# A change to a kernel

A Trainium2 kernel in raw Bass. Each change is traced through the code before it is run; then its result is given, and at the end why.

## The inputs

The reference program's inputs, by name, type and shape:

~~~text
x: float32 [64, 64, 256]
ctx_1024: float32 [64, 256, 256]
mask_BxS2_bf1: bool [64, 256]
L0_xattn_Wq: float32 [256, 256]
L0_xattn_bq: float32 [256]
L0_xattn_Wk: float32 [256, 256]
L0_xattn_bk: float32 [256]
L0_xattn_Wv: float32 [256, 256]
L0_xattn_bv: float32 [256]
L0_xattn_Wo: float32 [256, 256]
L0_xattn_bo: float32 [256]
L0_attn_w_qkv: float32 [256, 768]
L0_attn_proj_matrix: float32 [16, 16, 64]
L0_attn_w_out: float32 [256, 256]
L0_attn_b_out: float32 [256]
L0_ffn_ln1_w: float32 [256]
L0_ffn_c_attn_w: float32 [256, 768]
L0_ffn_c_proj_w: float32 [256, 256]
L0_ffn_ln2_w: float32 [256]
L0_ffn_router_w: float32 [256, 8]
L0_ffn_w1: float32 [256, 4096]
L0_ffn_w2: float32 [4096, 256]
~~~

## The kernel

This version passes the check below. Parts that the changes do not touch are left out, as marked.

~~~python
from contextlib import ExitStack
import concourse.bass as bass
from concourse import mybir
import numpy as np
F32 = mybir.dt.float32
U32 = mybir.dt.uint32
BF16 = mybir.dt.bfloat16
U8 = mybir.dt.uint8
ALU = mybir.AluOpType
ACT = mybir.ActivationFunctionType
AX = mybir.AxisListType
P = 128
B, SQ, D = 64, 64, 256
SK = 256
NH, HD = 16, 16
C = D // P
NP_ = NH // 2
FEAT = 64
E, FF = 8, 512
FB = FF // P
TILES = B * SQ // P
SLOTS = 2
ITERS = TILES // SLOTS
TOP = 2
ROWS = TOP * B * SQ
BLOCKS = ROWS // P + E
XW = D + 4
# ... lines 28 to 49 stand in the diff
             + ["var3", "xn3", "kB", "vB", "s3A", "m3A", "d3A", "s3B", "m3B", "d3B", "sumA", "sumB", "r3", "o3", "x3"]
             + ["var4", "xn4", "lg", "top", "ix", "ixf", "oh", "dl", "gate", "rk", "meta"])
POOL_STEPS = ["rs1", "xb1", "rs2", "xb2", "rs0", "rs3", "rs4", "sum", "copy", "sent"]
EPE_STEPS = ["xT", "up", "hT", "down"]
# ... lines 54 to 62 stand in the diff
             ("kpB", "dve", "kpB"), ("qpA", "dve", "qpA"), ("qpB", "dve", "qpB"), ("kvA", "act", "kv"),
             ("kvB", "dve", "kv"), ("aoA", "dve", "ao"), ("aoB", "dve", "ao"), ("aT2", "act", "aT2"),
             ("w2", "dve", "x2")]
# ... lines 66 to 71 stand in the diff
    def __init__(self, name, sems, steps):
# ... lines 73 to 75 left out
    def tick(self, u, name):
        assert self.steps[self.at[u] % len(self.steps)] == name, (name, self.steps[self.at[u] % len(self.steps)])
        self.at[u] += 1
        return self.sems[u], 1
    def done(self, u, name, i, bank=None):
        count = self.steps.index(name)
        if bank is not None and engine_that_reads(bank) == self.name:
            count = max(count, freed_at(bank, self.steps))
        return self.sems[u], i * len(self.steps) + self.credits[u] + count + 1
    def done_before(self, u, name, i):
        return self.sems[u], i * len(self.steps) + self.credits[u] - len(self.steps) + self.steps.index(name) + 1
# ... lines 87 to 93 left out
def build(nc, x, ctxT, mask, wq, bq, wk, bk, wv, bv, wo, bo, wqkv, proj, wout, bout, ln1, wattn, wproj, ln2,
          router, w1, w2, ident_d, hmask_d, causal_d, iota_d, before_d, earlier_d, row_d, dst_d, sorted_d, base_d, result_d, out):
    with ExitStack() as ctx:
        def sb(name, shape, dt=F32):
            return ctx.enter_context(nc.sbuf_tensor(name, shape, dt))
        def per_slot(name, shape, dt=F32):
            return [sb(f"{name}_{u}", shape, dt) for u in range(SLOTS)]
# ... lines 101 to 107 stand in the diff
        Wqkv, Wattn = (sb(n, [P, C, 3 * D]) for n in ("Wqkv", "Wattn"))
        Wout, Wproj = (sb(n, [P, C, D]) for n in ("Wout", "Wproj"))
        PB = sb("PB", [P, C, 8 * FEAT])
        Wr = sb("Wr", [P, C, E])
        before = sb("before", [P, P], BF16)
        ones_b = sb("ones_b", [P, P], BF16)
        earlier = sb("earlier", [P, E, E])
        W1 = sb("W1", [P, C, E * FF])
        W2 = sb("W2", [P, E * FB, D])
        bqT, bkT, bvT, ln1T, ln2T = (sb(n, [P, C]) for n in ("bqT", "bkT", "bvT", "ln1T", "ln2T"))
        bo_b, bout_b = (sb(n, [P, D]) for n in ("bo_b", "bout_b"))
        mhalf = sb("mhalf", [P, 1])
        x_in = per_slot("x_in", [P, D])
        ctxs = per_slot("ctxs", [P, C, 2, SK])
        mraw = per_slot("mraw", [P, 2, SK], U8)
        madd = per_slot("madd", [P, 2, SK])
# ... lines 124 to 130 left out
        qs = per_slot("qs", [P, C, P])
        qB = per_slot("qB", [P, 4, C, 2, 2, SQ])
        kT = per_slot("kT", [P, C, 2, SK])
# ... lines 134 to 141 stand in the diff
        at = xn
        qk = [pb[u][2][:, :, :].rearrange("p b (c t) -> p (b c) t", t=P) for u in range(SLOTS)]
        VW = NP_ * 34 + 30
        v2 = per_slot("v2", [P, 2, VW])
        kvb = per_slot("kvb", [P, 2, VW])
        kB = per_slot("kB", [P, C, 2, 8, SQ])
# ... lines 148 to 154 stand in the diff
        sc = [pb[u][0][:, 1, :] for u in range(SLOTS)]
        pos = per_slot("pos", [P, TOP], U32)
        dst = per_slot("dst", [P, TOP])
        used = sb("used", [P, E])
        first = sb("first", [P, E])
# ... lines 160 to 164 left out
        pbf = [[pb[u][r][:, :, :].rearrange("p a b -> p (a b)") for r in range(3)] for u in range(SLOTS)]
        ring = [[ctx.enter_context(nc.psum_tensor(f"ring{r}_{u}", [P, 512], F32)) for r in range(RING)]
# ... lines 167 to 175 left out
        ye = [(x_in[u], xres[u])[h] for u, h in VS]
        where = [sb(f"where_{v}", [P, 1], U32) for v in range(ESLOTS)]
        yd = [half_of(kT[u][:, :, :, :].rearrange("p a b c -> p (a b c)"), h, TOP * D) for u, h in VS]
# ... lines 179 to 185 stand in the diff
        block_loaded = [sem(f"block_loaded{v}") for v in range(ESLOTS)]
        result_sent = [sem(f"result_sent{v}") for v in range(ESLOTS)]
        tile_loaded = [sem(f"tile_loaded{v}") for v in range(ESLOTS)]
        first_added = [sem(f"first_added{v}") for v in range(ESLOTS)]
        second_added = [sem(f"second_added{v}") for v in range(ESLOTS)]
        out_stored = [sem(f"out_stored{v}") for v in range(ESLOTS)]
# ... lines 192 to 197 left out
        zeroed = sem("zeroed")
        ones_set = sem("ones_set")
        x_loaded = [sem(f"x_loaded{u}") for u in range(SLOTS)]
        ctx_loaded = [sem(f"ctx_loaded{u}") for u in range(SLOTS)]
        mask_loaded = [sem(f"mask_loaded{u}") for u in range(SLOTS)]
# ... lines 203 to 207 left out
        pe_ = Progress("pe", [sem(f"pe_steps{u}") for u in range(SLOTS)], PE_STEPS)
        act_ = Progress("act", [sem(f"act_steps{u}") for u in range(SLOTS)], ACT_STEPS)
        dve_ = Progress("dve", [sem(f"dve_steps{u}") for u in range(SLOTS)], DVE_STEPS)
        pool_ = Progress("pool", [sem(f"pool_steps{u}") for u in range(SLOTS)], POOL_STEPS)
        engine_of = {"act": act_, "dve": dve_}
        def bank(u, name):
            return ring[u][GROUP_AT[name] % RING]
        def reader_of(name):
            return engine_of[engine_that_reads(name)]
        def bank_free(u, name, i):
            engine = reader_of(name)
            return engine.sems[u], i * len(engine.steps) + engine.credits[u] + freed_at(name, engine.steps) + 1
        CHAIN = 10 + 21
        ITERS_WRITTEN = 2
        def in_turn(engine, half):
            half(0, 0, None, None)
            with engine.Fori(0, ITERS - 1) as i:
                half(1, i, 0, i)
                half(0, i + 1, 1, i)
# ... lines 227 to 286 stand in the diff
                for v in range(ESLOTS):
                    sp.wait_ge(*edve_.done_before(v, "y", i))
                    sp.sem_inc(sp_wait_taken, 1)
                    sp.dma_start(xs[v], sorted_d[bass.ds((i * ESLOTS + v) * P, P), :]).then_inc(block_loaded[v], 16)
            for v in range(ESLOTS):
                sp.wait_ge(*epool_.done(v, "sent", BLOCKS // ESLOTS - 1))
# ... lines 293 to 303 left out
        def _(pool):
# ... lines 305 to 319 left out
            for u in range(SLOTS):
                for b in range(2):
                    ones = v2[u][SQ * b:SQ * b + SQ, b, 0:NP_ * 34].rearrange("p (h w) -> p h w", w=17)[:, :, 16:17]
                    pool.memset(ones, 1.0).then_inc(zeroed, 1)
            for u in range(SLOTS):
# ... lines 325 to 331 stand in the diff
            def add_bias(u, i, n, src, bias):
                pool.tensor_tensor(xres[u][:, :], src[u][:, :], bias[:, :], ALU.add).then_inc(*pool_.tick(u, f"xb{n}"))
            def add_blocks(u, i):
                pool.tensor_tensor(xb[u][:, 0:D], xb[u][:, 0:D], xa[u][:, :], ALU.add).then_inc(*pool_.tick(u, "sum"))
# ... lines 336 to 349 left out
            def half(f, fi, s, si):
                def first(step, *args):
                    if f is not None:
                        step(f, fi, *args)
                def second(step, *args):
                    if s is not None:
                        step(s, si, *args)
# ... lines 357 to 362 left out
                first(rstd, 2)
# ... lines 364 to 369 stand in the diff
                    pool.wait_ge(*edve_.done(v, "y", i))
                    pool.sem_inc(pool_wait_taken, 1)
                    pool.indirect_dma_start(result_d, bass.IndirectOffsetOnAxis(ap=where[v][:, 0:1], axis=0), ye[v][:, :], None,
# ... lines 373 to 382 left out
        def _(pe):
            for u in range(SLOTS):
# ... lines 385 to 391 stand in the diff
                pe.wait_ge(*engine.done(u, step, i, bank=name))
                if reader_of(name) is not engine:
                    pe.wait_ge(*bank_free(u, name, i))
# ... lines 395 to 397 left out
            def features(u, name, col, w, w0, rhs, n):
                for c in range(C):
                    m = pe.matmul(bank(u, name)[:, col:col + n], w[:, c, w0:w0 + P], rhs(c),
                                  start=c == 0, stop=c == C - 1)
                return m
            def project_out(u, i, name, w, step, engine):
                pe.wait_ge(*engine.done(u, step, i, bank=name))
                if reader_of(name) is not engine:
                    pe.wait_ge(*bank_free(u, name, i))
# ... lines 407 to 428 stand in the diff
                pe.wait_ge(*act_.done(u, "xT1", i, bank="q1"))
                if reader_of("q1") is not act_:
                    pe.wait_ge(*bank_free(u, "q1", i))
# ... lines 432 to 578 left out
            def a_pair(u, i, p):
                if p + 2 < NP_:
                    a_scores(u, i, p + 2)
# ... lines 582 to 587 stand in the diff
                        step(f, fi, *args)
# ... lines 589 to 597 stand in the diff
                first(a_q)
# ... lines 599 to 614 left out
                second(c_pv)
# ... lines 616 to 622 stand in the diff
                second(d_route)
# ... lines 624 to 626 left out
            pe.wait_ge(experts_in, 32)
            with pe.Fori(0, BLOCKS // ESLOTS) as i:
# ... lines 629 to 664 left out
                e3 = e_up(3)
# ... lines 666 to 672 left out
        def _(act):
            for u in range(SLOTS):
                act.sem_inc(act_.sems[u], act_.credits[u])
                act.sem_inc(stored[u], 16)
# ... lines 677 to 683 stand in the diff
                src = bank(u, name)
                if scale is None:
                    a = act.activation(dst[:, :, :].rearrange("p c t -> p (c t)"), src[:, 0:C * P], ACT.Copy)
                else:
# ... lines 688 to 703 stand in the diff
                act.wait_ge(*pe_.done(u, "q1", i))
                for c in range(C):
                    a = act.activation(qs[u][:, c, :], bank(u, "q1")[:, c * P:(c + 1) * P], ACT.Identity,
                                       bias=bqT[:, c:c + 1])
                a.then_inc(*act_.tick(u, "q1"))
                act.wait_ge(*act_.done(u, "q1", i))
# ... lines 710 to 716 stand in the diff
            def b_out_t(u, i):
# ... lines 718 to 722 left out
            def d_x_t(u, i):
                copy_out(u, i, "xT4", xT[u], ln2T)
            def d_store(u, i):
                act.wait_ge(*dve_.done(u, "gate", i))
# ... lines 727 to 737 stand in the diff
                act.activation(pT[u][p % 2][:, :, :].rearrange("p a b -> p (a b)"), bank(u, f"pT{p}")[:, :],
                               ACT.Copy).then_inc(*act_.tick(u, f"pT{p}"))
# ... lines 740 to 750 left out
            def b_kv(u, i):
                act.wait_ge(*pe_.done(u, "kvA", i))
                src = bank(u, "kvA")[:, :].rearrange("p (j b w) -> p b j w", j=4, b=2)
                dst = kvb[u][:, :, 0:4 * 34].rearrange("p b (j w) -> p b j w", w=34)
# ... lines 755 to 758 left out
            def c_q(u, i):
                act.wait_ge(*pe_.done(u, "qk3", i))
                act.activation(qk[u][:, :, :].rearrange("p c t -> p (c t)"), bank(u, "qk3")[:, :],
                               ACT.Copy).then_inc(*act_.tick(u, "qk3"))
                act.wait_ge(*act_.done(u, "qk3", i))
# ... lines 764 to 775 stand in the diff
                    act.activation(pT[u][n][:, :, :].rearrange("p a b -> p (a b)"), bank(u, name)[:, :],
                                   ACT.Copy).then_inc(*act_.tick(u, name))
# ... lines 778 to 783 stand in the diff
                        step(f, fi, *args)
# ... lines 785 to 798 stand in the diff
                first(a_exp, 2)
# ... lines 800 to 812 left out
                first(a_exp, 7)
# ... lines 814 to 819 stand in the diff
                first(b_qk)
# ... lines 821 to 846 left out
        def _(dve):
            for u in range(SLOTS):
                dve.sem_inc(dve_.sems[u], dve_.credits[u])
                if u:
# ... lines 851 to 857 stand in the diff
            def link(u, i, ins):
                ins.then_inc(chain_links[u], 1)
                chained[u] += 1
                dve.wait_ge(chain_links[u], i * CHAIN + u * 3 * CHAIN + (chained[u] - 1) % CHAIN + 1)
# ... lines 862 to 867 left out
            def normalize(u, i, n, src, dst=xn):
                dve.wait_ge(*pool_.done(u, f"rs{n}", i))
                dve.tensor_scalar(dst[u][:, 0:D], src[:, 0:D], mv[u][:, 0:1], mv[u][:, 3:4], ALU.subtract,
                                  ALU.mult).then_inc(*dve_.tick(u, f"xn{n}"))
            def a_stats(u, i):
                dve.wait_ge(x_loaded[u], (i + 1) * 16)
                stats(u, i, 1, x_in[u])
# ... lines 875 to 888 stand in the diff
                dve.sem_inc(wait_taken, 1)
# ... lines 890 to 900 stand in the diff
                dve.wait_ge(*dve_.done(u, f"ri{p}", i))
# ... lines 902 to 937 left out
            def b_kv(u, i):
                dve.wait_ge(*pe_.done(u, "kvB", i))
                src = bank(u, "kvB")[:, :].rearrange("p (j b w) -> p b j w", j=4, b=2)
                dst = kvb[u][:, :, 4 * 34:8 * 34].rearrange("p b (j w) -> p b j w", w=34)
# ... lines 942 to 988 left out
            def c_keys(u, i):
                dve.wait_ge(*act_.done(u, "qk3", i))
# ... lines 991 to 997 stand in the diff
                src = bank(u, "v3")[:, :].rearrange("p (b j h d) -> p b j h d", b=2, j=NP_, h=2)
                dst = vB[u][:, :, 0:D].rearrange("p b (j h d) -> p b j h d", j=NP_, h=2)
# ... lines 1000 to 1003 left out
            def heads(ap):
                return ap.rearrange("p (h k) -> p h k", k=SQ)
            def c_max(u, i):
                for n, half in enumerate("AB"):
                    dve.wait_ge(*pe_.done(u, f"s3{half}", i))
                    dve.tensor_tensor(heads(pbf[u][n]), heads(bank(u, f"s3{half}")[:, :]),
# ... lines 1010 to 1020 stand in the diff
                    dve.wait_ge(*act_.done(u, f"e3{half}", i))
                    dve.tensor_reduce(su[u][:, 8 * n:8 * n + 8], heads(pbf[u][n]), AX.X,
                                      ALU.add).then_inc(*dve_.tick(u, f"sum{half}"))
                dve.wait_ge(*dve_.done(u, "sumB", i))
                dve.reciprocal(ri[u][:, :], su[u][:, :]).then_inc(*dve_.tick(u, "r3"))
# ... lines 1026 to 1038 left out
            def d_top(u, i):
                g = gt[u]
                dve.wait_ge(*pe_.done(u, "rt", i))
                dve.tensor_copy(g[:, 0:8], bank(u, "rt")[:, 0:E]).then_inc(*dve_.tick(u, "lg"))
                dve.wait_ge(*dve_.done(u, "lg", i))
                dve.sem_inc(wait_taken, 1)
                dve.max(g[:, 8:16], g[:, 0:8]).then_inc(*dve_.tick(u, "top"))
                dve.wait_ge(*dve_.done(u, "top", i))
                dve.sem_inc(wait_taken, 1)
                dve.max_index(gix[u][:, :], g[:, 8:16], g[:, 0:8]).then_inc(*dve_.tick(u, "ix"))
# ... lines 1049 to 1059 stand in the diff
                dve.wait_ge(*act_.done(u, "eg", i))
                link(u, i, dve.tensor_scalar(g[:, 33:34], g[:, 32:33], 1.0, None, ALU.add))
                link(u, i, dve.reciprocal(xb[u][:, D:D + 1], g[:, 33:34]))
                dve.tensor_tensor(xb[u][:, D + 1:D + 2], xb[u][:, D:D + 1], g[:, 32:33],
                                  ALU.mult).then_inc(*dve_.tick(u, "gate"))
            def d_place(u, i):
                s, r = sc[u], rk[u]
                end, over, over2, new, skip, ahead = (s[:, n * E:(n + 1) * E] for n in range(6))
                at_, hop = s[:, 48:64], s[:, 64:80]
# ... lines 1069 to 1071 left out
                dve.tensor_copy(r[:, :], bank(u, "rk")[:, 0:2 * TOP * E]).then_inc(*dve_.tick(u, "rk"))
# ... lines 1073 to 1087 left out
                dve.tensor_tensor(hop[:, 0:E], over, ahead, ALU.mult)
                link(u, i, dve.scalar_tensor_tensor(out=used[:, :], in0=new, scalar=-float(P), in1=end, op0=ALU.mult, op1=ALU.add))
                dve.tensor_reduce(hop[:, E:E + 1], new, AX.X, ALU.add)
# ... lines 1091 to 1097 stand in the diff
                dve.wait_ge(*pool_.done(u, "copy", i))
                for k in range(TOP):
                    last = xr[u][k][:, D:XW].bitcast(U32)
# ... lines 1101 to 1106 left out
            def half(f, fi, s, si):
                def first(step, *args):
                    if f is not None:
                        step(f, fi, *args)
                def second(step, *args):
                    if s is not None:
                        step(s, si, *args)
# ... lines 1114 to 1149 left out
                second(d_top)
# ... lines 1151 to 1156 stand in the diff
                def e_hT(v):
# ... lines 1158 to 1182 left out
_INS = ["x", "ctx_1024", "mask_BxS2_bf1", "L0_xattn_Wq", "L0_xattn_bq", "L0_xattn_Wk", "L0_xattn_bk", "L0_xattn_Wv",
# ... lines 1184 to 1186 left out
def kernel(**inputs):
    import concourse.bacc as bacc
    from concourse.bass_utils import run_bass_kernel_spmd
    arrays = {n: np.ascontiguousarray(inputs[n]) for n in _INS}
    arrays["x"] = arrays["x"].reshape(B * SQ, D)
# ... lines 1192 to 1199 stand in the diff
    empty = np.zeros((P, XW), np.uint32)
    empty[:, D + 1] = NOWHERE
    arrays["empty_row"] = empty.view(np.float32)
# ... lines 1203 to 1212 left out
~~~

## The check

Each version is built for the chip and then run in the instruction-level simulator with its race detector on. The run must end, and the outputs must be finite and agree with the reference within bounds. A version can fail by a data race, a semaphore race, a deadlock, NaN or inf, wrong values, a read of memory that it has not written, or a refusal by the build. The simulator fills memory that was never written with NaN and refuses most reads of bytes that still belong to an earlier tile.

## Change 1, to the kernel above

~~~diff
--- before.py
+++ after.py
@@ -28,22 +28,24 @@
 NOWHERE = 1 << 20
 ESLOTS = 4
 SCALE = float(HD) ** -0.5
+assert SCALE == 0.25
 EPS = 1e-5
-NEG = -3.4e38
+MASKED = 3.4e38
 RING = 3
-PE_STEPS = (["k1a", "k1b", "v1a", "v1b", "xT1", "q1", "s0", "s1"]
+NEXT = ["k1a", "k1b", "v1a", "v1b"]
+PE_STEPS = (["xT1", "q1", "s0", "s1"]
             + [n for p in range(NP_) for n in (([f"s{p + 2}"] if p + 2 < NP_ else []) + [f"pT{p}"] + ([f"pv{p - 1}"] if p else []))]
             + [f"pv{NP_ - 1}", "w1"]
             + ["xT2", "qk2", "v2", "kpA", "kpB", "qpA", "qpB", "kvA", "kvB", "aoA", "aoB", "aT2", "w2"]
             + ["xT3", "qk3", "v3", "s3A", "s3B", "pT3A", "pT3B", "o3A", "o3B", "aT3", "w3"]
-            + ["xT4", "rt", "rk"])
-ACT_STEPS = (["k1a", "k1b", "v1a", "v1b", "xT1", "q1", "qB", "exp0"] + [n for p in range(NP_) for n in (([f"exp{p + 1}"] if p + 1 < NP_ else []) + [f"pT{p}"])]
+            + NEXT + ["xT4", "rt", "rk"])
+ACT_STEPS = (["xT1", "q1", "qB", "exp0"] + [n for p in range(NP_) for n in (([f"exp{p + 1}"] if p + 1 < NP_ else []) + [f"pT{p}"])]
              + ["xT2", "qk2", "ekA", "ekB", "eqA", "eqB", "kv", "aT2"]
              + ["xT3", "qk3", "kB", "e3A", "e3B", "pT3A", "pT3B", "aT3"]
-             + ["xT4", "eg"])
-DVE_STEPS = (["var1", "xn1", "madd", "qB", "max0", "nb0", "max1", "nb1"]
+             + NEXT + ["xT4", "eg"])
+DVE_STEPS = (["var1", "xn1", "madd", "qB", "min0", "min1"]
              + [n for p in range(NP_) for n in ([f"ri{p}", f"nrm{p}"]
-                                                + ([f"max{p + 2}", f"nb{p + 2}"] if p + 2 < NP_ else []))]
+                                                + ([f"min{p + 2}"] if p + 2 < NP_ else []))]
              + ["o1a", "o1", "x1"]
              + ["var2", "xn2", "v2", "tkA", "kpA", "tkB", "kpB", "tqA", "qpA", "tqB", "qpB", "kv",
                 "den", "rden", "ao", "x2", "var0", "h0"]
@@ -54,9 +56,8 @@
 EACT_STEPS = ["xT", "gelu"]
 EDVE_STEPS = ["hT", "y"]
 EPOOL_STEPS = ["sent"]
-GROUPS = ([("k1a", "act", "k1a"), ("k1b", "act", "k1b"), ("v1a", "act", "v1a"), ("v1b", "act", "v1b"),
-           ("xT1", "act", "xT1"), ("q1", "act", "q1"), ("s0", "dve", "max0"), ("s1", "dve", "max1")]
-          + [n for p in range(NP_) for n in (([(f"s{p + 2}", "dve", f"max{p + 2}")] if p + 2 < NP_ else [])
+GROUPS = ([("xT1", "act", "xT1"), ("q1", "act", "q1"), ("s0", "dve", "min0"), ("s1", "dve", "min1")]
+          + [n for p in range(NP_) for n in (([(f"s{p + 2}", "dve", f"min{p + 2}")] if p + 2 < NP_ else [])
                                              + [(f"pT{p}", "act", f"pT{p}")])]
           + [("w1", "dve", "x1")]
           + [("xT2", "act", "xT2"), ("qk2", "act", "qk2"), ("v2", "dve", "v2"), ("kpA", "dve", "kpA"),
@@ -66,6 +67,7 @@
           + [("xT3", "act", "xT3"), ("qk3", "act", "qk3"), ("v3", "dve", "vB"), ("s3A", "dve", "s3A"),
              ("s3B", "dve", "s3B"), ("pT3A", "act", "pT3A"), ("pT3B", "act", "pT3B"), ("o3A", "dve", "o3"),
              ("o3B", "dve", "o3"), ("aT3", "act", "aT3"), ("w3", "dve", "x3")]
+          + [(name, "act", name) for name in NEXT]
           + [("xT4", "act", "xT4"), ("rt", "dve", "lg"), ("rk", "dve", "rk")])
 GROUP_AT = {name: n for n, (name, _, _) in enumerate(GROUPS)}
 class Progress:
@@ -101,7 +103,7 @@
         def sem(name):
             return ctx.enter_context(nc.semaphore(name))
         ident = sb("ident", [P, P])
-        hmask = sb("hmask", [P, 2])
+        hmask = sb("hmask", [P, 4])
         causal = sb("causal", [P, SQ])
         iota8 = sb("iota8", [P, E])
         Wq, Wk, Wv, Wo = (sb(n, [P, C, D]) for n in ("Wq", "Wk", "Wv", "Wo"))
@@ -134,8 +136,7 @@
         vS = per_slot("vS", [P, 2, 2, D])
         pb = [[sb(f"pb{r}_{u}", [P, 2, SK]) for r in range(3)] for u in range(SLOTS)]
         pT = [[sb(f"pT{r}_{u}", [P, 4, P]) for r in range(2)] for u in range(SLOTS)]
-        mx = per_slot("mx", [P, 2 * NP_])
-        nb = per_slot("nb", [P, 2 * NP_])
+        mn = per_slot("mn", [P, 2 * NP_])
         su = per_slot("su", [P, 2 * NP_])
         ri = per_slot("ri", [P, 2 * NP_])
         aT = qs
@@ -148,7 +149,6 @@
         vB = per_slot("vB", [P, 2, D + 32])
         gt = per_slot("gt", [P, 64])
         gix = per_slot("gix", [P, 8], U32)
-        oh = per_slot("oh", [P, TOP * E])
         ohb = per_slot("ohb", [P, TOP * E], BF16)
         rk = per_slot("rk", [P, 2 * TOP * E])
         cum8 = [pb[u][0][:, 0, 0:E * E].rearrange("p (a b) -> p a b", a=E) for u in range(SLOTS)]
@@ -179,7 +179,10 @@
         bd = [half_of(vS[u][:, :, :, :].rearrange("p a b c -> p (a b c)"), h, XW) for u, h in VS]
         banks = [b for u in range(SLOTS) for b in ring[u] + [psO[u]]]
         ebank = [banks[2 * v:2 * v + 2] for v in range(ESLOTS)]
+        first_weights_in = sem("first_weights_in")
         weights_in = sem("weights_in")
+        first_made = [sem(f"first_made{u}") for u in range(SLOTS)]
+        first_kept = [sem(f"first_kept{u}") for u in range(SLOTS)]
         experts_in = sem("experts_in")
         rows_cleared = sem("rows_cleared")
         rows_sent = [sem(f"rows_sent{u}") for u in range(SLOTS)]
@@ -227,60 +230,65 @@
             half(1, ITERS - 1, 0, ITERS - 1)
             half(None, None, 1, ITERS - 1)
         block = ctx.enter_context(nc.Block())
-        loads = [
-            (ident[:, :], ident_d), (hmask[:, :], hmask_d), (causal[:, :], causal_d),
-            (iota8[:, :], iota_d), (before[:, :], before_d), (earlier[:, :, :], earlier_d),
-            *((dst[u][:, :], dst_d[u]) for u in range(SLOTS)),
-            (Wq[:, :, :], wq.rearrange("(c p) n -> p c n", p=P)),
-            (bqT[:, :], bq.rearrange("(c p) -> p c", p=P)),
+        first_loads = [
+            (ident[:, :], ident_d),
             (Wk[:, :, :], wk.rearrange("(c p) n -> p c n", p=P)),
             (bkT[:, :], bk.rearrange("(c p) -> p c", p=P)),
             (Wv[:, :, :], wv.rearrange("(c p) n -> p c n", p=P)),
+            (bo_b[:, :], bo.rearrange("(o n) -> o n", o=1).to_broadcast([P, D])),
+            (Wq[:, :, :], wq.rearrange("(c p) n -> p c n", p=P)),
+            (bqT[:, :], bq.rearrange("(c p) -> p c", p=P)),
+            (hmask[:, :], hmask_d),
             (bvT[:, :], bv.rearrange("(c p) -> p c", p=P)),
-            (bo_b[:, :], bo.rearrange("(o n) -> o n", o=1).to_broadcast([P, D])),
+            (bout_b[:, :], bout.rearrange("(o n) -> o n", o=1).to_broadcast([P, D])),
+        ]
+        loads = [
             (Wo[:, :, :], wo.rearrange("(c p) n -> p c n", p=P)),
             (Wqkv[:, :, :], wqkv.rearrange("(c p) n -> p c n", p=P)),
             (Wout[:, :, :], wout.rearrange("(c p) n -> p c n", p=P)),
-            (bout_b[:, :], bout.rearrange("(o n) -> o n", o=1).to_broadcast([P, D])),
             (ln1T[:, :], ln1.rearrange("(c p) -> p c", p=P)),
             (Wattn[:, :, :], wattn.rearrange("(c p) n -> p c n", p=P)),
             (Wproj[:, :, :], wproj.rearrange("(c p) n -> p c n", p=P)),
+            (causal[:, :], causal_d), (iota8[:, :], iota_d), (before[:, :], before_d), (earlier[:, :, :], earlier_d),
+            *((dst[u][:, :], dst_d[u]) for u in range(SLOTS)),
             (ln2T[:, :], ln2.rearrange("(c p) -> p c", p=P)),
             (Wr[:, :, :], router.rearrange("(c p) n -> p c n", p=P)),
         ]
+        NF = len(first_loads)
         NW = len(loads) + NH
         @block.sync
         def _(sp):
             with nc.allow_non_contiguous_dma(reason="biases laid along partitions, once"):
-                for dst, src in loads:
-                    sp.dma_start(dst, src).then_inc(weights_in, 16)
-            sp.wait_ge(zeroed, 1)
-            for h in range(NH):
-                r = HD * (h % 8)
-                sp.dma_start(PB[r:r + HD, h // 8, FEAT * (h % 8):FEAT * (h % 8) + FEAT], proj[h]).then_inc(weights_in, 16)
-            sp.wait_ge(weights_in, 16 * NW)
-            sp.dma_start(sorted_d.rearrange("(s p) n -> s p n", p=P),
-                         row_d.unsqueeze(0).to_broadcast([BLOCKS, P, XW])).then_inc(rows_cleared, 16)
-            sp.dma_start(W1[:, :, :], w1.rearrange("(c p) n -> p c n", p=P)).then_inc(experts_in, 16)
-            sp.dma_start(W2[:, :, :], w2.rearrange("(f p) n -> p f n", p=P)).then_inc(experts_in, 16)
-            with sp.Fori(0, ITERS) as i:
+                for dst_, src in first_loads:
+                    sp.dma_start(dst_, src).then_inc(first_weights_in, 16)
+            def load_x(u, t):
+                sp.dma_start(x_in[u][:, :], x[bass.ds((t * SLOTS + u) * P, P), :]).then_inc(x_loaded[u], 16)
+            def load_mask(u, t):
+                sp.dma_start(mraw[u][:, :, :], mask[bass.ds((t * SLOTS + u) * 2, 2), :].rearrange("(o b) k -> o b k", o=1)
+                             .to_broadcast([P, 2, SK])).then_inc(mask_loaded[u], 16)
+            def load_context(u, t):
+                for b in range(2):
+                    sp.dma_start(ctxs[u][:, :, b, :], ctxT[bass.ds(((t * SLOTS + u) * 2 + b) * D, D), :]
+                                 .rearrange("(c p) k -> p c k", p=P)).then_inc(ctx_loaded[u], 16)
+            for u in range(SLOTS):
+                load_context(u, 0)
+                load_x(u, 0)
+                load_mask(u, 0)
+            for u in range(SLOTS):
+                sp.wait_ge(first_made[u], len(NEXT))
+            with sp.Fori(0, ITERS - 1) as i:
                 for u in range(SLOTS):
-                    sp.wait_ge(*dve_.done_before(u, "xn1", i))
+                    sp.wait_ge(*dve_.done(u, "xn1", i))
                     sp.sem_inc(sp_wait_taken, 1)
-                    sp.wait_ge(*pool_.done_before(u, "xb1", i))
+                    sp.wait_ge(*pool_.done(u, "xb1", i))
                     sp.sem_inc(sp_wait_taken, 1)
-                    sp.dma_start(x_in[u][:, :], x[bass.ds((i * SLOTS + u) * P, P), :]).then_inc(x_loaded[u], 16)
-                    sp.wait_ge(*dve_.done_before(u, "madd", i))
+                    load_x(u, i + 1)
+                    sp.wait_ge(*dve_.done(u, "madd", i))
                     sp.sem_inc(sp_wait_taken, 1)
-                    sp.dma_start(mraw[u][:, :, :],
-                                 mask[bass.ds((i * SLOTS + u) * 2, 2), :].rearrange("(o b) k -> o b k", o=1)
-                                 .to_broadcast([P, 2, SK])).then_inc(mask_loaded[u], 16)
+                    load_mask(u, i + 1)
                     sp.wait_ge(*pe_.done_before(u, "v1b", i))
                     sp.sem_inc(sp_wait_taken, 1)
-                    for b in range(2):
-                        sp.dma_start(ctxs[u][:, :, b, :],
-                                     ctxT[bass.ds(((i * SLOTS + u) * 2 + b) * D, D), :]
-                                     .rearrange("(c p) k -> p c k", p=P)).then_inc(ctx_loaded[u], 16)
+                    load_context(u, i + 1)
             for u in range(SLOTS):
                 sp.wait_ge(*pool_.done(u, "sent", ITERS - 1))
             with sp.Fori(0, BLOCKS // ESLOTS) as i:
@@ -325,7 +333,7 @@
                 pool.sem_inc(pool_.sems[u], pool_.credits[u])
             for v in range(ESLOTS):
                 pool.sem_inc(epool_.sems[v], epool_.credits[v])
-            pool.wait_ge(weights_in, 16 * NW)
+            pool.wait_ge(first_weights_in, 16 * NF)
             def rstd(u, i, n):
                 pool.wait_ge(*dve_.done(u, f"var{n}", i))
                 pool.tensor_tensor(mv[u][:, 3:4], mv[u][:, 2:3], mhalf[:, :], ALU.pow).then_inc(*pool_.tick(u, f"rs{n}"))
@@ -364,6 +372,8 @@
                 first(add_bias, 2, xa, bout_b)
                 second(copy_rows)
                 second(sort_rows)
+                if s is None:
+                    pool.wait_ge(weights_in, 16 * NW)
             in_turn(pool, half)
             with pool.Fori(0, BLOCKS // ESLOTS) as i:
                 def send(v):
@@ -385,7 +395,7 @@
                 pe.sem_inc(pe_.sems[u], pe_.credits[u])
             for v in range(ESLOTS):
                 pe.sem_inc(epe_.sems[v], epe_.credits[v])
-            pe.wait_ge(weights_in, 16 * NW)
+            pe.wait_ge(first_weights_in, 16 * NF)
             pe.wait_ge(state_set, SLOTS + 4)
             pe.wait_ge(zeroed, 1 + 4 * SLOTS + 2 * SLOTS)
             def transpose_x(u, i, name, source, step, engine=dve_):
@@ -407,22 +417,27 @@
                 for c in range(C):
                     m = pe.matmul(bank(u, name)[:, 0:D], aT[u][:, c, :], w[:, c, :], start=c == 0, stop=c == C - 1)
                 m.then_inc(*pe_.tick(u, name))
-            def a_keys(u, i):
-                pe.wait_ge(ctx_loaded[u], (i + 1) * 32)
-                for c2, name in enumerate(("k1a", "k1b")):
-                    pe.wait_ge(*bank_free(u, name, i))
-                    m = features(u, name, 0, Wk, c2 * P,
-                                 lambda c: ctxs[u][:, c, :, :].rearrange("p b k -> p (b k)"), 2 * SK)
-                    m.then_inc(*pe_.tick(u, name))
-            def a_values(u, i):
-                for b, name in enumerate(("v1a", "v1b")):
-                    pe.wait_ge(*bank_free(u, name, i))
-                    for kh in range(2):
-                        for c in range(C):
-                            m = pe.matmul(bank(u, name)[:, kh * D:(kh + 1) * D],
-                                          ctxs[u][:, c, b, kh * P:(kh + 1) * P], Wv[:, c, :],
-                                          start=c == 0, stop=c == C - 1)
-                    m.then_inc(*pe_.tick(u, name))
+            def project_context(u, n, psum):
+                if n < C:
+                    for c in range(C):
+                        m = pe.matmul(psum[:, :], Wk[:, c, n * P:(n + 1) * P], ctxs[u][:, c, :, :].rearrange("p b k -> p (b k)"),
+                                      start=c == 0, stop=c == C - 1)
+                    return m
+                for kh in range(2):
+                    for c in range(C):
+                        m = pe.matmul(psum[:, kh * D:(kh + 1) * D], ctxs[u][:, c, n - C, kh * P:(kh + 1) * P], Wv[:, c, :],
+                                      start=c == 0, stop=c == C - 1)
+                return m
+            def next_context(u, i, *parts):
+                if isinstance(i, int) and i == ITERS - 1:
+                    pe.wait_ge(*pe_.done(u, "w3", i))
+                    for n in parts:
+                        pe.sem_inc(*pe_.tick(u, NEXT[n]))
+                    return
+                pe.wait_ge(ctx_loaded[u], (i + 2) * 32)
+                for n in parts:
+                    pe.wait_ge(*bank_free(u, NEXT[n], i))
+                    project_context(u, n, bank(u, NEXT[n])).then_inc(*pe_.tick(u, NEXT[n]))
             def a_x_t(u, i):
                 transpose_x(u, i, "xT1", xn[u], "xn1")
             def a_q(u, i):
@@ -582,6 +597,14 @@
                 a_probs_t(u, i, p)
                 if p:
                     a_pv(u, i, p - 1)
+            for u in range(SLOTS):
+                pe.wait_ge(ctx_loaded[u], 32)
+                for n in range(len(NEXT)):
+                    if n >= RING:
+                        pe.wait_ge(first_kept[u], n - RING + 1)
+                    project_context(u, n, ring[u][n % RING]).then_inc(first_made[u], 1)
+            for u in range(SLOTS):
+                pe.wait_ge(first_kept[u], len(NEXT))
             def half(f, fi, s, si):
                 def first(step, *args):
                     if f is not None:
@@ -589,9 +612,7 @@
                 def second(step, *args):
                     if s is not None:
                         step(s, si, *args)
-                first(a_keys)
                 second(b_keys)
-                first(a_values)
                 second(b_queries)
                 first(a_x_t)
                 second(b_kv)
@@ -616,7 +637,11 @@
                 second(c_out_t)
                 first(a_pair, 7)
                 second(c_project)
+                second(next_context, 0, 1)
+                second(next_context, 2, 3)
                 first(a_pv, 7)
+                if s is None:
+                    pe.wait_ge(weights_in, 16 * NW)
                 first(a_project)
                 second(d_x_t)
                 first(b_x_t)
@@ -677,7 +702,14 @@
             for v in range(ESLOTS):
                 act.sem_inc(eact_.sems[v], eact_.credits[v])
                 act.sem_inc(out_stored[v], 16)
-            act.wait_ge(weights_in, 16 * NW)
+            with nc.allow_non_contiguous_dma(reason="layer norms' weights laid along partitions, once"):
+                for dst_, src in loads:
+                    act.dma_start(dst_, src).then_inc(weights_in, 16)
+            act.wait_ge(zeroed, 1)
+            for h in range(NH):
+                r = HD * (h % 8)
+                act.dma_start(PB[r:r + HD, h // 8, FEAT * (h % 8):FEAT * (h % 8) + FEAT], proj[h]).then_inc(weights_in, 16)
+            act.wait_ge(first_weights_in, 16 * NF)
             act.wait_ge(zeroed, 1 + 4 * SLOTS + 2 * SLOTS)
             def copy_out(u, i, name, dst, scale=None):
                 act.wait_ge(*pe_.done(u, name, i))
@@ -688,16 +720,20 @@
                     for c in range(C):
                         a = act.activation(dst[:, c, :], src[:, c * P:(c + 1) * P], ACT.Copy, scale=scale[:, c:c + 1])
                 a.then_inc(*act_.tick(u, name))
-            def a_keys(u, i):
-                for c, name in enumerate(("k1a", "k1b")):
-                    act.wait_ge(*pe_.done(u, name, i))
-                    act.activation(kT[u][:, c, :, :].rearrange("p b k -> p (b k)"), bank(u, name)[:, :], ACT.Identity,
-                                   bias=bkT[:, c:c + 1]).then_inc(*act_.tick(u, name))
-            def a_values(u, i):
-                for b, name in enumerate(("v1a", "v1b")):
-                    act.wait_ge(*pe_.done(u, name, i))
-                    act.activation(vS[u][:, b, :, :].rearrange("p k n -> p (k n)"), bank(u, name)[:, :],
-                                   ACT.Copy).then_inc(*act_.tick(u, name))
+            def keep_context(u, n, psum):
+                if n < C:
+                    return act.activation(kT[u][:, n, :, :].rearrange("p b k -> p (b k)"), psum[:, :], ACT.Identity,
+                                          bias=bkT[:, n:n + 1])
+                return act.activation(vS[u][:, n - C, :, :].rearrange("p k n -> p (k n)"), psum[:, :], ACT.Copy)
+            def next_context(u, i, *parts):
+                if isinstance(i, int) and i == ITERS - 1:
+                    act.wait_ge(*act_.done(u, "aT3", i))
+                    for n in parts:
+                        act.sem_inc(*act_.tick(u, NEXT[n]))
+                    return
+                for n in parts:
+                    act.wait_ge(*pe_.done(u, NEXT[n], i))
+                    keep_context(u, n, bank(u, NEXT[n])).then_inc(*act_.tick(u, NEXT[n]))
             def a_x_t(u, i):
                 copy_out(u, i, "xT1", xT[u])
             def a_q(u, i):
@@ -710,7 +746,7 @@
                 for j in range(4):
                     r = slice(32 * j, 32 * j + 32)
                     a = act.activation(qB[u][r, j, :, :, 1, :].rearrange("p c b q -> p (c b) q"),
-                                       qs[u][r, :, :].rearrange("p c (b q) -> p (c b) q", b=2), ACT.Copy, scale=hmask[r, 1:2])
+                                       qs[u][r, :, :].rearrange("p c (b q) -> p (c b) q", b=2), ACT.Copy, scale=hmask[r, 3:4])
                 a.then_inc(*act_.tick(u, "qB"))
             def b_x_t(u, i):
                 copy_out(u, i, "xT2", xT[u])
@@ -727,11 +763,11 @@
                 act.wait_ge(*pool_.done(u, "sum", i))
                 act.dma_start(base_d[bass.ds((i * SLOTS + u) * P, P), :], xb[u][:, :]).then_inc(stored[u], 16)
             def a_exp(u, i, p):
-                act.wait_ge(*dve_.done(u, f"nb{p}", i))
+                act.wait_ge(*dve_.done(u, f"min{p}", i))
                 for b in range(2):
                     n = 2 * p + b
-                    a = act.activation(pb[u][p % 3][:, b, :], pb[u][p % 3][:, b, :], ACT.Exp, bias=nb[u][:, n:n + 1],
-                                       scale=SCALE, accum_out=su[u][:, n:n + 1])
+                    a = act.activation(pb[u][p % 3][:, b, :], pb[u][p % 3][:, b, :], ACT.Exp, bias=mn[u][:, n:n + 1],
+                                       scale=-1.0, accum_out=su[u][:, n:n + 1])
                 a.then_inc(*act_.tick(u, f"exp{p}"))
             def a_pt(u, i, p):
                 act.wait_ge(*pe_.done(u, f"pT{p}", i))
@@ -764,12 +800,12 @@
                 for j in range(4):
                     r = slice(32 * j, 32 * j + 32)
                     a = act.activation(kB[u][r, :, :, 2 * j + 1, :].rearrange("p c b k -> p (c b) k"),
-                                       qk[u][r, C:2 * C, :].rearrange("p c (b k) -> p (c b) k", b=2), ACT.Copy, scale=hmask[r, 1:2])
+                                       qk[u][r, C:2 * C, :].rearrange("p c (b k) -> p (c b) k", b=2), ACT.Copy, scale=hmask[r, 3:4])
                 a.then_inc(*act_.tick(u, "kB"))
             def c_exp(u, i):
                 for n, half in enumerate("AB"):
                     act.wait_ge(*dve_.done(u, f"d3{half}", i))
-                    act.activation(pbf[u][n], pbf[u][n], ACT.Exp, scale=SCALE).then_inc(*act_.tick(u, f"e3{half}"))
+                    act.activation(pbf[u][n], pbf[u][n], ACT.Exp, scale=-1.0).then_inc(*act_.tick(u, f"e3{half}"))
             def c_pt(u, i):
                 for n, name in enumerate(("pT3A", "pT3B")):
                     act.wait_ge(*pe_.done(u, name, i))
@@ -778,6 +814,10 @@
             def d_gate(u, i):
                 act.wait_ge(*dve_.done(u, "dl", i))
                 act.activation(gt[u][:, 32:33], gt[u][:, 24:25], ACT.Exp).then_inc(*act_.tick(u, "eg"))
+            for u in range(SLOTS):
+                for n in range(len(NEXT)):
+                    act.wait_ge(first_made[u], n + 1)
+                    keep_context(u, n, ring[u][n % RING]).then_inc(first_kept[u], 1)
             def half(f, fi, s, si):
                 def first(step, *args):
                     if f is not None:
@@ -785,14 +825,18 @@
                 def second(step, *args):
                     if s is not None:
                         step(s, si, *args)
-                first(a_keys)
                 second(b_exp, "k")
-                first(a_values)
                 second(b_exp, "q")
                 first(a_x_t)
                 second(b_kv)
                 first(a_q)
                 first(a_exp, 0)
+                if s is None:
+                    act.wait_ge(weights_in, 16 * NW)
+                    act.dma_start(sorted_d.rearrange("(s p) n -> s p n", p=P),
+                                  row_d.unsqueeze(0).to_broadcast([BLOCKS, P, XW])).then_inc(rows_cleared, 16)
+                    act.dma_start(W1[:, :, :], w1.rearrange("(c p) n -> p c n", p=P)).then_inc(experts_in, 16)
+                    act.dma_start(W2[:, :, :], w2.rearrange("(f p) n -> p f n", p=P)).then_inc(experts_in, 16)
                 second(b_out_t)
                 first(a_exp, 1)
                 first(a_pt, 0)
@@ -814,6 +858,8 @@
                 first(a_pt, 6)
                 second(c_out_t)
                 first(a_pt, 7)
+                second(next_context, 0, 1)
+                second(next_context, 2, 3)
                 second(d_x_t)
                 first(b_x_t)
                 second(d_gate)
@@ -851,7 +897,7 @@
                     dve.sem_inc(chain_links[u], u * 3 * CHAIN)
             for v in range(ESLOTS):
                 dve.sem_inc(edve_.sems[v], edve_.credits[v])
-            dve.wait_ge(weights_in, 16 * NW)
+            dve.wait_ge(first_weights_in, 16 * NF)
             dve.wait_ge(state_set, SLOTS + 4)
             dve.wait_ge(zeroed, 1 + 4 * SLOTS + 2 * SLOTS)
             chained = [0] * SLOTS
@@ -875,14 +921,14 @@
             def a_norm(u, i):
                 normalize(u, i, 1, x_in[u])
                 dve.wait_ge(mask_loaded[u], (i + 1) * 16)
-                dve.tensor_scalar(madd[u][:, :, :], mraw[u][:, :, :], -NEG, NEG, ALU.mult,
+                dve.tensor_scalar(madd[u][:, :, :], mraw[u][:, :, :], -MASKED, MASKED, ALU.mult,
                                   ALU.add).then_inc(*dve_.tick(u, "madd"))
             def a_query(u, i):
                 dve.wait_ge(*act_.done(u, "q1", i))
                 for j in range(4):
                     r = slice(32 * j, 32 * j + 32)
                     t = dve.tensor_scalar(qB[u][r, j, :, :, 0, :].rearrange("p c b q -> p (c b) q"),
-                                          qs[u][r, :, :].rearrange("p c (b q) -> p (c b) q", b=2), hmask[r, 0:1], None, ALU.mult)
+                                          qs[u][r, :, :].rearrange("p c (b q) -> p (c b) q", b=2), hmask[r, 2:3], None, ALU.mult)
                 t.then_inc(*dve_.tick(u, "qB"))
             def a_max(u, i, p):
                 dve.wait_ge(*pe_.done(u, f"s{p}", i))
@@ -890,11 +936,8 @@
                 for b in range(2):
                     n = 2 * p + b
                     t = dve.tensor_tensor_reduce(pb[u][p % 3][:, b, :], bank(u, f"s{p}")[:, b * SK:(b + 1) * SK],
-                                                 madd[u][:, b, :], 1.0, NEG, ALU.add, ALU.max, mx[u][:, n:n + 1])
-                t.then_inc(*dve_.tick(u, f"max{p}"))
-                dve.wait_ge(*dve_.done(u, f"max{p}", i))
-                dve.tensor_scalar(nb[u][:, 2 * p:2 * p + 2], mx[u][:, 2 * p:2 * p + 2], -SCALE, None,
-                                  ALU.mult).then_inc(*dve_.tick(u, f"nb{p}"))
+                                                 madd[u][:, b, :], 1.0, MASKED, ALU.add, ALU.min, mn[u][:, n:n + 1])
+                t.then_inc(*dve_.tick(u, f"min{p}"))
             def a_divide(u, i, p):
                 dve.wait_ge(*act_.done(u, f"exp{p}", i))
                 dve.reciprocal(ri[u][:, 2 * p:2 * p + 2], su[u][:, 2 * p:2 * p + 2]).then_inc(*dve_.tick(u, f"ri{p}"))
@@ -991,7 +1034,7 @@
                 for j in range(4):
                     r = slice(32 * j, 32 * j + 32)
                     t = dve.tensor_scalar(kB[u][r, :, :, 2 * j, :].rearrange("p c b k -> p (c b) k"),
-                                          qk[u][r, C:2 * C, :].rearrange("p c (b k) -> p (c b) k", b=2), hmask[r, 0:1], None, ALU.mult)
+                                          qk[u][r, C:2 * C, :].rearrange("p c (b k) -> p (c b) k", b=2), hmask[r, 2:3], None, ALU.mult)
                 t.then_inc(*dve_.tick(u, "kB"))
             def c_value(u, i):
                 dve.wait_ge(*pe_.done(u, "v3", i))
@@ -1010,11 +1053,11 @@
                                       causal[:, :].unsqueeze(1).to_broadcast([P, 8, SQ]),
                                       ALU.add).then_inc(*dve_.tick(u, f"s3{half}"))
                     dve.wait_ge(*dve_.done(u, f"s3{half}", i))
-                    dve.tensor_reduce(mx[u][:, 8 * n:8 * n + 8], heads(pbf[u][n]), AX.X,
-                                      ALU.max).then_inc(*dve_.tick(u, f"m3{half}"))
+                    dve.tensor_reduce(mn[u][:, 8 * n:8 * n + 8], heads(pbf[u][n]), AX.X,
+                                      ALU.min).then_inc(*dve_.tick(u, f"m3{half}"))
                     dve.wait_ge(*dve_.done(u, f"m3{half}", i))
                     dve.tensor_tensor(heads(pbf[u][n]), heads(pbf[u][n]),
-                                      mx[u][:, 8 * n:8 * n + 8].unsqueeze(2).to_broadcast([P, 8, SQ]),
+                                      mn[u][:, 8 * n:8 * n + 8].unsqueeze(2).to_broadcast([P, 8, SQ]),
                                       ALU.subtract).then_inc(*dve_.tick(u, f"d3{half}"))
             def c_sum(u, i):
                 for n, half in enumerate("AB"):
@@ -1049,11 +1092,8 @@
                 dve.wait_ge(*dve_.done(u, "ix", i))
                 dve.tensor_copy(g[:, 16:24], gix[u][:, :]).then_inc(*dve_.tick(u, "ixf"))
                 dve.wait_ge(*dve_.done(u, "ixf", i))
-                for k in range(TOP):
-                    dve.tensor_scalar(oh[u][:, k * E:(k + 1) * E], iota8[:, :], g[:, 16 + k:17 + k], None, ALU.is_equal)
-                for k in range(TOP):
-                    t = dve.tensor_scalar(ohb[u][:, k * E:(k + 1) * E], iota8[:, :], g[:, 16 + k:17 + k], None, ALU.is_equal)
-                t.then_inc(*dve_.tick(u, "oh"))
+                dve.tensor_tensor(ohb[u][:, :].rearrange("p (k e) -> p k e", k=TOP), iota8[:, :].unsqueeze(1).to_broadcast([P, TOP, E]),
+                                  g[:, 16:18].unsqueeze(2).to_broadcast([P, TOP, E]), ALU.is_equal).then_inc(*dve_.tick(u, "oh"))
                 dve.tensor_tensor(g[:, 24:25], g[:, 9:10], g[:, 8:9], ALU.subtract).then_inc(*dve_.tick(u, "dl"))
             def d_gate(u, i):
                 g = gt[u]
@@ -1091,7 +1131,7 @@
                 link(u, i, dve.scalar_tensor_tensor(out=first[:, :], in0=new, scalar=float(P), in1=first[:, :], op0=ALU.mult, op1=ALU.add))
                 link(u, i, dve.tensor_tensor(first[:, :], first[:, :], hop[:, 0:E], ALU.add))
                 link(u, i, dve.scalar_tensor_tensor(out=unused[:, :], in0=hop[:, E:E + 1], scalar=float(P), in1=unused[:, :], op0=ALU.mult, op1=ALU.add))
-                link(u, i, dve.tensor_tensor(at_, at_, oh[u][:, :], ALU.mult))
+                link(u, i, dve.tensor_tensor(at_, at_, ohb[u][:, :], ALU.mult))
                 link(u, i, dve.tensor_reduce(gt[u][:, 40:42], both_(at_), AX.X, ALU.add))
                 dve.wait_ge(*pool_.done_before(u, "sent", i))
                 dve.tensor_copy(pos[u][:, :], gt[u][:, 40:42])
@@ -1151,6 +1191,8 @@
                 second(d_gate)
                 first(b_value)
                 second(d_place)
+                if s is None:
+                    dve.wait_ge(weights_in, 16 * NW)
             in_turn(dve, half)
             assert chained == [CHAIN * ITERS_WRITTEN] * SLOTS, chained
             with dve.Fori(0, BLOCKS // ESLOTS) as i:
@@ -1192,8 +1234,9 @@
     arrays["ctx_1024"] = np.ascontiguousarray(arrays["ctx_1024"].transpose(0, 2, 1)).reshape(B * D, SK)
     q = np.arange(P) % SQ
     arrays["ident"] = np.eye(P, dtype=np.float32)
-    arrays["hmask"] = (np.arange(P)[:, None] // HD % 2 == np.arange(2)[None, :]).astype(np.float32)
-    arrays["causal"] = np.where(np.arange(SQ)[None, :] > q[:, None], NEG, 0.0).astype(np.float32)
+    parity = (np.arange(P)[:, None] // HD % 2 == np.arange(2)[None, :]).astype(np.float32)
+    arrays["hmask"] = np.concatenate([parity, np.where(parity > 0, -SCALE, 0.0).astype(np.float32)], axis=1)
+    arrays["causal"] = np.where(np.arange(SQ)[None, :] > q[:, None], MASKED, 0.0).astype(np.float32)
     arrays["iota8"] = np.tile(np.arange(E, dtype=np.float32), (P, 1))
     arrays["before"] = np.triu(np.ones((P, P), np.float32), 1).astype(mybir.dt.np(BF16))
     arrays["earlier"] = np.broadcast_to(np.tril(np.ones((E, E), np.float32), -1), (P, E, E)).copy()
~~~

### Trace

1. Hunks in order.
- Constants and step tables: `NEXT` moves from the head of the PE and ACT steps and of `GROUPS` to just before `xT4`; `max`/`nb` become one `min`.
- Buffers: `hmask` goes to 4 columns, `mx`/`nb` become `mn`, `oh` goes. New semaphores are `first_weights_in`, `first_made`, `first_kept`.
- SP: loads split in two, tile 0 loaded before the loop, tile i+1 inside it.
- Pool, PE, ACT, DVE: start on `first_weights_in`, wait for `weights_in` in the half with `s is None`. ACT issues the other weights, `PB`, `sorted_d`, `W1`, `W2`.
- PE/ACT: a prologue projects the first contexts; `next_context` projects tile i+1 in the second part.
- Scores: negative scaling, min, exp with `scale=-1.0`. Routing: one bf16 one-hot.

2. Weight counts. `first_loads` has 10 entries, so 160. `loads` has 14 (six matrices and `ln1T`, four tables, two `dst`, `ln2T`, `Wr`, with `Wo` included), plus 16 `PB` pieces: 30, so 480. All waits ask for the full totals, so the Trainium skill's warning about DMAs sharing one semaphore (a partial count says nothing about which bytes landed) does not bite.

3. Is a late weight read early? Before `first(a_project)` PE uses `ident`, `Wq`, `Wk`, `Wv`, all in the first list; `Wo`, `Wqkv` and `PB` come after its wait. ACT's first part uses `bkT` and `bqT`; `copy_out(u, i, "xT2", xT[u])` has no scale. Pool uses `bo_b` and `bout_b`, both first. DVE uses `hmask` first; `causal`, `iota8` and `earlier` belong to second parts, after the wait that ends the first half. `PB` DMAs still follow `act.wait_ge(zeroed, 1)`. Closed for the printed reads.

4. Prologue. PE waits for `ctx_loaded[u]` at 32 and fills ring banks 0, 1, 2. For n = 3 it waits for `first_kept[u]` ≥ 1, then reuses bank 0, which ACT has read. ACT waits for `first_made` n+1 each time. PE then waits for `first_kept` 4 on both slots, so every bank is empty before `half`. No cycle: ACT's waits ahead of it depend only on DMAs and Pool's memsets.

5. Bank numbering. Groups are 4 + 14 + 1 + 13 + 11 = 43 before `NEXT`; `k1a`..`v1b` are 43..46 (banks 1, 2, 0, 1), then `xT4` 47 (2), `rt` 48 (0), `rk` 49 (1). `k1a` follows `o3B` (DVE `o3`), `k1b` follows `aT3` (ACT), `v1a` follows `w3` (DVE `x3`), `v1b` follows `k1a`. `next_context` waits on `bank_free` for each. At the wrap, `xT1` follows `rt` and `q1` follows `rk`, now freed by DVE; `a_q` has `if reader_of("q1") is not act_` for that. The body of `freed_at` is left out, but the old table also wrapped at 50 groups.

6. Does the last tile break the bank chain, since nothing is projected? With `i == ITERS - 1` (int 15), PE waits for its own `w3` and ACT for its own `aT3` before the bare increments, so a sequencer increment cannot overtake a pending completion. The real earlier user of `xT4`'s bank 2 is `aT3`, which ACT finished before its `k1b` increment. For `rt`'s bank 0 it is `w3`, read at `x3`, and `xT4` already needs `xn4`, after `x3`. For `rk`'s bank 1 it is `o3B`, read before `x3`. Closed.

7. Step order. PE emits `w3`, four `NEXT`, then `xT4`; ACT emits `aT3`, four `NEXT`, then `xT4`. Both match the tables, and the int branch ticks the same four, so `tick` asserts hold.

8. Context loads. Tile 0 gives 32. Loop trip i loads tile i+1, so `(i + 2) * 32` is exact: 64 at i = 0, 288 at i = 7, 512 at i = 14. Overwrite: trip 0 follows `first_made[u]` = 4; trip 7 waits `done_before("v1b", 7)`, the projection of tile 7 made during tile 6. `x_in` waits for `xn1` and `xb1` of tile i, `mraw` for `madd`. The SP loop runs 15 trips, each wait served by first-part work of the same tile. Closed.

9. `kT` and `vS` are now rewritten late in tile i. Their tile-i readers under these names are the scores and `pv` matmuls, long before `w3`; ACT has since waited on later PE steps. The visible aliases `yd` and `bd` belong to the experts' closing stage. Some alias lines are left out.

10. Can the wait for `x3` in `next_context(2, 3)` hang? PE then holds back the other slot's `a_pv(7)` and `a_project`. `x3` needs `w3`, already issued. A cycle needs DVE to place the other slot's `o1` before this `x3`; that part of DVE's half is left out. ACT issues `a_pt 7` before its own `next_context`, so the printed queues close without a cycle.

11. Score sign. `hmask[:, 2:4]` holds -0.25 on its parity, so scores arrive as -s/4. `madd` is 0 for mask 1 and 3.4e38 for mask 0, both finite. `mn` is minus the maximum, and `exp(-1.0 * y + mn)` gives exp(s/4 - max). A masked entry becomes exp(-3.4e38) = 0; a fully masked row gives exp(0), as before. In self-attention `d = y - min`, masked about 3.4e38, still inside fp32, then `scale=-1.0`. Values agree.

12. Dropping `nb`: ACT reads `pb` and `mn` after `min{p}`, incremented by the second of two in-order DVE instructions. `c_max` rewrites `mn` after DVE waited for `exp7` in `a_divide`. Fewer ticks match the shortened table.

13. One-hot. `iota8` broadcast [P,2,8] against `g[:, 16:18]` broadcast writes exact 0/1 in bf16. Both inputs are in SBUF from partition 0, legal on VectorE by the Trainium skill, which converts operands to fp32 internally. `at_ * ohb` in `d_place` follows the `rk` wait, itself after PE read `ohb`. Link counts stay at `CHAIN`.

14. `rows_cleared` and `experts_in` keep their increments (16, and 32), only issued from ACT; HWDGE serves SP and ACT alike. Space shrinks: `nb` and `oh` go.

15. Weighing. No printed line shows a fault. The riskiest new access is PE writing `v1a` into the bank of `w3`, closed by `pe.wait_ge(*bank_free(u, NEXT[n], i))`; the remaining doubt is DVE's unprinted order around `x3`, which would show as a deadlock. The forecast is a pass.

Verdict before the run: it passes the check (chance of passing: 79 in 100).

### Result

The version passed the check.

## Why change 1 passed

A near version failed with a semaphore race:

~~~text
SemaphoreRace: DVE (I-4360) waits for semaphore $168 pe_steps0 >= 979, which can be met by PE (I-1725) (incremented it to 978), PE (I-1739) (incremented it to 979) and also by PE (I-1725) (incremented it to 978), PE (I-1740) (incremented it to 980): on hardware the wait may pass after either.
~~~

From that version to this one:

~~~diff
--- before.py
+++ after.py
@@ -431,4 +431,5 @@
             def next_context(u, i, *parts):
                 if isinstance(i, int) and i == ITERS - 1:
+                    pe.wait_ge(*pe_.done(u, "w3", i))
                     for n in parts:
                         pe.sem_inc(*pe_.tick(u, NEXT[n]))
@@ -727,4 +728,5 @@
             def next_context(u, i, *parts):
                 if isinstance(i, int) and i == ITERS - 1:
+                    act.wait_ge(*act_.done(u, "aT3", i))
                     for n in parts:
                         act.sem_inc(*act_.tick(u, NEXT[n]))
~~~

The easiest place to break was the last tile. There `next_context` projects nothing and only counts: `pe.sem_inc(*pe_.tick(u, NEXT[n]))`. The Trainium skill's PSUM page states the rule: the sequencer waits for earlier instructions to be dispatched, not completed, so a bare increment can fire while a matmul is in flight.

`pe.wait_ge(*pe_.done(u, "w3", i))` keeps it right, and `act.wait_ge(*act_.done(u, "aT3", i))` does the same on ACT.

The near version lacked both. `PE_STEPS` has 58 entries and `w3` is at index 50, so its wait at tile 15 is 15·58 + 50 + 1 = 921 plus credits; the message's 979 fits credits of 58. DVE's wait is then for `w3`, the result that `x3` reads. I-1725 (to 978) is likely the end of `aT3`, I-1739 (to 979) the last `w3` matmul, and I-1740 (to 980) the first bare increment. The message lets either of the last two meet the wait, so DVE could read the bank before `w3` finished. With the wait, I-1740's counterpart cannot come before `w3` completes. The message shows only PE and slot 0; the ACT twin is not run alone.

On a chip. No chip run of this version is shown, and a pass in the simulator leaves that open.

The trace in hindsight. Step 6 decided it: it names both waits and says "a sequencer increment cannot overtake a pending completion". Step 15 ranks the `v1a` bank reuse as riskiest, while the near run broke at step 6's place.

Step 2, "six matrices", with `Wr` listed again, sums to 15; the matrices besides `Wr` are five (`Wo`, `Wqkv`, `Wout`, `Wattn`, `Wproj`), and the total of 14 stands. Step 8, "each wait served by first-part work of the same tile": the `v1b` wait is `done_before`, served by second-part work of tile i-1, or at trip 0 by credits.

The pass settles step 10's deadlock doubt for the simulator. Steps 5, 9, 10 and 13 leaned on left-out lines.

To carry over. When a skipped step is replaced by a bare `sem_inc` on a counter that engine instructions also increment on completion, check that the engine first waits for its own last counted instruction, or that the bare increment is ordered after each wait it could otherwise help to meet.
